# Transposed-key staging: a third PSUM bank and a new split of the copies between the Scalar and Vector engines

A Trainium2 kernel in raw Bass, reviewed for correctness before it was run.

## The reference

~~~python
import numpy as np
import jax
import jax.numpy as jnp
def _softmax(x, axis=-1):
    return jax.nn.softmax(x, axis=axis)
def _gelu(x):
    return jax.nn.gelu(x, approximate=True)
def _silu(x):
    return jax.nn.silu(x)
def _sigmoid(x):
    return jax.nn.sigmoid(x)
def _layernorm(x, axis=-1, eps=1e-05):
    m = jnp.mean(x, axis=axis, keepdims=True)
    v = jnp.var(x, axis=axis, keepdims=True)
    return (x - m) / jnp.sqrt(v + eps)
def _scatter_add(tgt, idx, src, axis=0):
    return tgt.at[idx].add(src)
def _segment_sum(src, seg, n):
    return jax.ops.segment_sum(src, seg, n)
kernel_name = 'mk_rec_standalone_d1_rec_r8_ef249e'
def setup_inputs(seed: int=0):
    np.random.seed(seed)
    _w = jnp.asarray
    def _rec_inputs():
        import jax
        import jax.numpy as jnp
        _rk = jax.random.key(seed)
        r_q = -9.80646e-05 + 1.00041 * jax.random.normal(jax.random.fold_in(_rk, 1), (2048, 128), jnp.float32)
        r_k = -9.97791e-05 + 0.999858 * jax.random.normal(jax.random.fold_in(_rk, 2), (2048, 200, 128), jnp.float32)
        r_mask = jax.random.randint(jax.random.fold_in(_rk, 3), (2048, 200), 0, 2, jnp.int32)
        return (r_q, r_k, r_mask)
    r_q, r_k, r_mask = _rec_inputs()
    def _L0_rec_setup():
        import jax, jax.numpy as jnp
        import numpy as np
        B, L, D, H = (512, 200, 128, 64)
        NEG = -1000000000.0
        key = jax.random.key(seed)
        ks = jax.random.split(key, 6)
        q = jax.random.normal(ks[0], (B, D), dtype=jnp.float32)
        k = jax.random.normal(ks[1], (B, L, D), dtype=jnp.float32)
        mask = jax.random.randint(ks[2], (B, L), 0, 2, dtype=jnp.int32)
        W1 = jax.random.normal(ks[3], (4 * D, H), dtype=jnp.float32) * (1.0 / np.sqrt(4 * D))
        b1 = jnp.zeros((H,), dtype=jnp.float32)
        alpha = jnp.full((1,), 0.25, dtype=jnp.float32)
        W2 = jax.random.normal(ks[4], (H, 1), dtype=jnp.float32) * (1.0 / np.sqrt(H))
        b2 = jnp.zeros((1,), dtype=jnp.float32)
        return {'q': q, 'k': k, 'mask': mask, 'W1': W1, 'b1': b1, 'alpha': alpha, 'W2': W2, 'b2': b2}
    _L0_rec_all = _L0_rec_setup()
    _L0_rec_in = {k: v for k, v in _L0_rec_all.items() if k in ('W1', 'b1', 'alpha', 'W2', 'b2')}
    del _L0_rec_all
    return {'r_q': r_q, 'r_k': r_k, 'r_mask': r_mask, 'L0_rec_W1': _L0_rec_in['W1'], 'L0_rec_b1': _L0_rec_in['b1'], 'L0_rec_alpha': _L0_rec_in['alpha'], 'L0_rec_W2': _L0_rec_in['W2'], 'L0_rec_b2': _L0_rec_in['b2']}
def reference(r_q, r_k, r_mask, L0_rec_W1, L0_rec_b1, L0_rec_alpha, L0_rec_W2, L0_rec_b2):
    import jax
    import jax.numpy as jnp
    def _L0_rec_ref(q, k, mask, W1, b1, alpha, W2, b2):
        import jax, jax.numpy as jnp
        import numpy as np
        B, L, D, H = (512, 200, 128, 64)
        NEG = -1000000000.0
        qe = jnp.broadcast_to(q[:, None, :], k.shape)
        feat = jnp.concatenate([qe, k, qe - k, qe * k], axis=-1)
        h = feat @ W1 + b1
        h = jnp.where(h >= 0, h, alpha[0] * h)
        a = (h @ W2 + b2)[..., 0]
        a = jnp.where(mask == 0, jnp.float32(NEG), a)
        w = jax.nn.softmax(a, axis=-1)
        return jnp.einsum('bl,bld->bd', w, k)
    y = _L0_rec_ref(r_q, r_k, r_mask, L0_rec_W1, L0_rec_b1, L0_rec_alpha, L0_rec_W2, L0_rec_b2)
    return y
_drawn_inputs = setup_inputs
def setup_inputs(seed=0):
    import zlib
    import numpy as np
    out = dict(_drawn_inputs(seed))
    spreads = {'L0_rec_b1': (0.0, 0.275)}
    factors = {}
    for name, (base, spread) in spreads.items():
        noise = np.random.default_rng([zlib.crc32(name.encode()), seed]).standard_normal(out[name].shape)
        drawn = base * np.exp(spread * noise) if base else spread * noise
        out[name] = jnp.asarray(drawn.astype(out[name].dtype))
    for name, factor in factors.items():
        out[name] = (out[name] * factor).astype(out[name].dtype)
    return out
~~~

## The kernel before

This version passed the check below.

~~~python
from contextlib import ExitStack
import concourse.bass as bass
from concourse import mybir
F32 = mybir.dt.float32
I32 = mybir.dt.int32
ALU = mybir.AluOpType
ACT = mybir.ActivationFunctionType
AX_X = mybir.AxisListType.X
P = 128
B, L, D, H = 2048, 200, 128, 64
SUB = 16
KP = P // SUB
J = L // KP
TILES = B // SUB
GT = 4
GB = GT * SUB
GROUPS = TILES // GT
SLOTS = 8
LAG = 5
PAIRS = SUB // 2
PHASES = 4
BATCH = 4
BATCHES = [(j, min(j + BATCH, J)) for j in range(0, J, BATCH)]
NB = len(BATCHES)
QUADS = 4
QP = P // QUADS
HALF_Q = QP // 2
NEG = -1000000000.0
JV = 10
POOL_CUTS = [JV] + [JV + (J - JV) * q // (PHASES - 1) for q in range(PHASES)]
EVEN, ODD = (NB + 1) // 2, NB // 2
def ge(eng, sem, value):
    if not isinstance(value, int) or value > 0:
        eng.wait_ge(sem, value)
def run_steps(eng, step):
    for s in range(SLOTS):
        step(0, s)
    with eng.Fori(1, TILES // SLOTS - 1) as it:
        for s in range(SLOTS):
            step(it, s)
    for n in range(TILES - SLOTS, TILES + LAG + 1):
        step(n // SLOTS, n % SLOTS)
def tile_at(it, s, back=0):
    at = s - back
    return it * SLOTS + at, at % SLOTS, it * (SLOTS // GT) + at // GT, at % GT
def round_of(it, s, back=0):
    return it + (s - back) // SLOTS
def inside(n, least, end):
    return not isinstance(n, int) or least <= n < end
def attention_pooling(nc, r_q, r_k, r_mask, W1, b1, alpha, W2, b2, out):
    k_tiles = r_k.rearrange("(n b) (i j) d -> n (b i) (j d)", b=SUB, i=KP)
    mask_rows = r_mask.rearrange("(g s c w) l -> g c s w l", s=GT, c=QUADS, w=SUB // QUADS)
    out_rows = out.rearrange("(g s p) d -> g p s d", s=GT, p=SUB)
    probs_dram = nc.dram_tensor("probs_scratch", [2, P, L], F32, kind="Internal").ap()
    probs_tiles = probs_dram.rearrange("x (c h s w) (i j) -> x h s c (w i) j", c=QUADS, h=2, s=GT, i=KP)[:, 0]
    with ExitStack() as ctx:
        def sb(name, shape, dt=F32):
            return ctx.enter_context(nc.sbuf_tensor(name, shape, dt))
        def ps(name, shape):
            return ctx.enter_context(nc.psum_tensor(name, shape, F32))
        def sem(name):
            return ctx.enter_context(nc.semaphore(name))
        keys = sb("keys", [P, SLOTS, J * D])
        keysT = sb("keysT", [P, 2, J * P])
        weff = sb("weff", [P, 2, SUB, H])
        weff_q = sb("weff_q", [P, SUB, H])
        hidden = sb("hidden", [P, 2, PAIRS // 2, L])
        act = sb("act", [P, 2, PAIRS // 2, L])
        masks = sb("masks", [P, 2, L], I32)
        masked = sb("masked", [P, 2, L], I32)
        logits = sb("logits", [P, L])
        expd = sb("expd", [P, L])
        probs = sb("probs", [P, 2, L])
        probs_k = sb("probs_k", [P, 2, GT, J])
        pool_w = sb("pool_w", [P, 2, J - JV, SUB])
        parts = sb("parts", [P, 2, D])
        products = sb("products", [P, JV * D])
        parts_v = sb("parts_v", [P, 2, D])
        pooled = sb("pooled", [SUB, 2, GT * D])
        neg_max = sb("neg_max", [P, 1])
        exp_sum = sb("exp_sum", [P, 1])
        inv_sum = sb("inv_sum", [P, 1])
        ident = sb("ident", [P, P])
        own_b = sb("own_b", [P, SUB])
        quad_b = sb("quad_b", [P, SUB])
        neg = sb("neg", [P, L])
        q_sb = sb("q_sb", [P, B // P, D])
        qT = sb("qT", [P, B])
        w1 = sb("w1", [P, 4, H])
        wq_f = sb("wq_f", [P, H])
        wk_f = sb("wk_f", [P, H])
        wp_f = sb("wp_f", [P, H])
        wsum = sb("wsum", [P, 2, H])
        al = sb("al", [P, 1])
        sgn2 = sb("sgn2", [P, 1])
        sgn = sb("sgn", [P, 1])
        b1c = sb("b1c", [P, 1])
        b1s = sb("b1s", [P, 1])
        b2c = sb("b2c", [P, 1])
        w2c = sb("w2c", [P, 1])
        w2win = sb("w2win", [P, 2 * HALF_Q - 2])
        bias = sb("bias", [P, B // 2])
        trP = [ps(f"trP{x}", [P, BATCH * P]) for x in range(2)]
        hP = [ps(f"hP{x}", [P, 512]) for x in range(2)]
        scoreP = ps("scoreP", [P, 512])
        partP = ps("partP", [P, 512])
        pooledP = ps("pooledP", [P, 512])
        keys_in = [sem(f"keys_in{x}") for x in range(SLOTS)]
        mask_in = [sem(f"mask_in{x}") for x in range(2)]
        params_in = sem("params_in")
        consts_done = sem("consts_done")
        consts_base = sem("consts_base")
        zeroed = sem("zeroed")
        fold = sem("fold")
        qT_trans = sem("qT_trans")
        qT_done = sem("qT_done")
        bias_mm = sem("bias_mm")
        setup_done = sem("setup_done")
        trans_done = sem("trans_done")
        keysT_even = sem("keysT_even")
        keysT_odd = sem("keysT_odd")
        products_done = sem("products_done")
        parts_v_done = sem("parts_v_done")
        weffq_done = sem("weffq_done")
        weff_done = sem("weff_done")
        main_done = sem("main_done")
        hidden_done = sem("hidden_done")
        act_done = sem("act_done")
        score_done = sem("score_done")
        logits_read = sem("logits_read")
        mask_ready = sem("mask_ready")
        logits_masked = sem("logits_masked")
        max_done = sem("max_done")
        exp_done = sem("exp_done")
        inv_done = sem("inv_done")
        probs_done = sem("probs_done")
        probs_out = sem("probs_out")
        probs_in = [sem(f"probs_in{x}") for x in range(2 * GT)]
        poolw_done = sem("poolw_done")
        part_done = sem("part_done")
        parts_done = sem("parts_done")
        pooled_done = sem("pooled_done")
        pooled_moved = sem("pooled_moved")
        out_done = [sem(f"out_done{x}") for x in range(2)]
        PARAMS = 9 * 16
        CONSTS = 4 + QUADS + 2
        block = ctx.enter_context(nc.Block())
        @block.sync
        def _(sp):
            def load_keys(n, s):
                sp.dma_start(keys[:, s, :], k_tiles[n]).then_inc(keys_in[s], 16)
            def load_mask(g, x):
                for c in range(QUADS):
                    sp.dma_start(masks[QP * c:QP * c + HALF_Q, x, :],
                                 mask_rows[g, c]).then_inc(mask_in[x], 16)
            sp.dma_start(w1[:], W1.rearrange("(c p) h -> p c h", p=P)).then_inc(params_in, 16)
            sp.dma_start(al[:], alpha.rearrange("(a b) -> a b", b=1).broadcast_to([P, 1])).then_inc(params_in, 16)
            sp.dma_start(b2c[:], b2.rearrange("(a b) -> a b", b=1).broadcast_to([P, 1])).then_inc(params_in, 16)
            for r in range(2):
                sp.dma_start(b1c[H * r:H * r + H, :], b1.rearrange("(a b) -> a b", b=1)).then_inc(params_in, 16)
                sp.dma_start(w2c[H * r:H * r + H, :], W2).then_inc(params_in, 16)
            q_v = r_q.rearrange("(t p) d -> p t d", p=P)
            load_keys(0, 0)
            for h in range(2):
                sp.dma_start(q_sb[:, 8 * h:8 * h + 8, :], q_v[:, 8 * h:8 * h + 8, :]).then_inc(params_in, 16)
            for n in range(1, SLOTS):
                load_keys(n, n)
                if n == 2:
                    sp.wait_ge(zeroed, 1)
                    load_mask(0, 0)
                    load_mask(1, 1)
            def step(it, s):
                n = tile_at(it, s)[0]
                if s % GT == 2 and inside(n, GT, TILES - GT):
                    g, x = tile_at(it, s)[2] + 1, (s // GT + 1) % 2
                    ge(sp, mask_ready, g - 1)
                    sp.wait_ge(zeroed, 1)
                    load_mask(g, x)
                if inside(n, LAG, TILES - SLOTS + LAG):
                    ge(sp, products_done, n - LAG + 1)
                    ge(sp, part_done, n - LAG + 1)
                    load_keys(n - LAG + SLOTS, (s - LAG) % SLOTS)
                if (s - LAG - 1) % GT == GT - 1 and inside(n, LAG + GT, TILES + LAG + 1):
                    g, x = tile_at(it, s, LAG + 1)[2], (s - LAG - 1) % SLOTS // GT
                    ge(sp, pooled_moved, g + 1)
                    sp.dma_start(out_rows[g], pooled[:, x, :].rearrange("p (s d) -> p s d", s=GT)
                                 ).then_inc(out_done[x], 16)
            run_steps(sp, step)
            for x in range(2):
                sp.wait_ge(out_done[x], 16 * (GROUPS // 2))
        @block.gpsimd
        def _(pool):
            g_ = nc.gpsimd
            g_.memset(ident[:], 0.0).then_inc(consts_base, 1)
            g_.memset(own_b[:], 1.0).then_inc(consts_base, 1)
            g_.memset(quad_b[:], 0.0).then_inc(consts_base, 1)
            g_.memset(neg[:], NEG).then_inc(consts_done, 1)
            pool.wait_ge(consts_base, 3)
            g_.affine_select(out=ident[:], in_=ident[:], compare_op=ALU.not_equal, fill=1.0, base=0,
                             pattern=[[-1, P]], channel_multiplier=1).then_inc(consts_done, 1)
            g_.affine_select(out=own_b[:], in_=own_b[:], compare_op=ALU.is_ge, fill=0.0, base=0,
                             pattern=[[-KP, SUB]], channel_multiplier=1).then_inc(consts_base, 1)
            pool.wait_ge(consts_base, 4)
            g_.affine_select(out=own_b[:], in_=own_b[:], compare_op=ALU.is_ge, fill=0.0, base=KP - 1,
                             pattern=[[KP, SUB]], channel_multiplier=-1).then_inc(consts_done, 1)
            for c in range(QUADS):
                if c:
                    pool.wait_ge(consts_base, 4 + c)
                g_.affine_select(out=quad_b[:], in_=quad_b[:], compare_op=ALU.not_equal, fill=1.0,
                                 base=-QP * c, pattern=[[-1, SUB]], channel_multiplier=1
                                 ).then_inc(consts_base if c < QUADS - 1 else consts_done, 1)
            pool.wait_ge(setup_done, 1)
            def weights(n, x):
                if isinstance(n, int):
                    q_n = qT[:, n * SUB:(n + 1) * SUB]
                else:
                    q_n = qT[:, bass.ds(n * SUB, SUB)]
                ge(pool, weff_done, n)
                g_.tensor_tensor(weff_q[:], q_n.unsqueeze(2).broadcast_to([P, SUB, H]),
                                 wp_f[:].unsqueeze(1).broadcast_to([P, SUB, H]), ALU.mult
                                 ).then_inc(weffq_done, 1)
                ge(pool, weffq_done, n + 1)
                ge(pool, main_done, (n - 1) * PHASES)
                g_.tensor_tensor(weff[:, x, :, :], weff_q[:], wk_f[:].unsqueeze(1).broadcast_to([P, SUB, H]),
                                 ALU.add).then_inc(weff_done, 1)
            weights(0, 0)
            def step(it, s):
                n = tile_at(it, s)[0]
                if inside(n, LAG, TILES + LAG):
                    m, ms, _, sg = tile_at(it, s, LAG)
                    x = ms // GT % 2
                    pool.wait_ge(probs_in[GT * x + sg], (round_of(it, s, LAG) + 1) * 16)
                    ge(pool, part_done, m - 1)
                    g_.tensor_tensor(pool_w[:, ms % 2, :, :],
                                     probs_k[:, x, sg, JV:J].unsqueeze(2).broadcast_to([P, J - JV, SUB]),
                                     own_b[:].unsqueeze(1).broadcast_to([P, J - JV, SUB]), ALU.mult
                                     ).then_inc(poolw_done, 1)
                if inside(n, 0, TILES - 1):
                    weights(n + 1, (s + 1) % 2)
            run_steps(pool, step)
        @block.scalar
        def _(act_e):
            a_ = nc.scalar
            act_e.wait_ge(setup_done, 1)
            def hidden_pairs(n, s, q):
                ge(act_e, main_done, n * PHASES + q + 1)
                for k in range(2):
                    u = 2 * q + k
                    a, v = u // (PAIRS // 2), u % (PAIRS // 2)
                    if v == 0:
                        ge(act_e, act_done, 2 * n + a - 1)
                    if isinstance(n, int):
                        bias_u = bias[:, n * PAIRS + u:n * PAIRS + u + 1]
                    else:
                        bias_u = bias[:, bass.ds(n * PAIRS + u, 1)]
                    a_.activation(hidden[:, a, v, :], hP[q % 2][:, k * L:(k + 1) * L], ACT.Identity,
                                  bias=bias_u).then_inc(hidden_done, 1)
            def move_batch(n, s, b):
                if b == 0:
                    ge(act_e, main_done, (n - 1) * PHASES)
                ge(act_e, trans_done, n * NB + b + 1)
                j0, j1 = BATCHES[b]
                a_.activation(keysT[:, s % 2, j0 * P:j1 * P], trP[(s * NB + b) % 2][:, 0:(j1 - j0) * P],
                              ACT.Copy).then_inc(keysT_even, 1)
            for b in range(0, NB, 2):
                move_batch(0, 0, b)
            def step(it, s):
                n = tile_at(it, s)[0]
                if inside(n, LAG + 1, TILES + LAG + 1):
                    m, ms, _, _ = tile_at(it, s, LAG + 1)
                    ge(act_e, part_done, m + 1)
                    ge(act_e, pooled_done, m - 1)
                    a_.activation(parts[:, ms % 2, :], partP[:, 0:D], ACT.Copy).then_inc(parts_done, 1)
                for q in range(PHASES):
                    if inside(n, 0, TILES - 1):
                        move_batch(n + 1, (s + 1) % SLOTS, 2 * q)
                    scored = s % GT == 0 and inside(n, GT, TILES + 1)
                    g, x = tile_at(it, s, GT)[2], (s // GT + 1) % 2
                    if q == 2 and scored:
                        ge(act_e, poolw_done, (g - 1) * GT)
                        ge(act_e, products_done, (g - 1) * GT)
                        ge(act_e, probs_done, g + 1)
                        act_e.dma_start(probs_dram[x], probs[:, x, :]).then_inc(probs_out, 16)
                    t = q + 1 if s % GT == 1 else 0
                    if (q == 3 and scored) or (t in range(1, GT) and inside(n, GT, TILES + GT)):
                        g, x = tile_at(it, s, GT)[2], (s // GT + 1) % 2
                        if t == 0:
                            ge(act_e, probs_out, (g + 1) * 16)
                        act_e.dma_start(probs_k[:, x, t, :], probs_tiles[x, t]
                                        ).then_inc(probs_in[GT * x + t], 16)
                    if q == 1 and scored:
                        ge(act_e, max_done, g + 1)
                        ge(act_e, probs_done, g)
                        a_.activation(expd[:], logits[:], ACT.Exp, bias=neg_max[:], accum_out=exp_sum[:]
                                      ).then_inc(exp_done, 1)
                    if inside(n, 0, TILES):
                        hidden_pairs(n, s, q)
                    if q == 2 and (s - LAG - 1) % GT == GT - 1 and inside(n, LAG + GT, TILES + LAG + 1):
                        _, ms, g, _ = tile_at(it, s, LAG + 1)
                        x = ms // GT % 2
                        ge(act_e, pooled_done, (g + 1) * GT)
                        ge(act_e, out_done[x], round_of(it, s, LAG + 1) * 16)
                        a_.activation(pooled[:, x, :], pooledP[0:SUB, :], ACT.Copy).then_inc(pooled_moved, 1)
            run_steps(act_e, step)
        @block.vector
        def _(dve):
            v_ = nc.vector
            v_.memset(scoreP[:], 0.0)
            v_.memset(partP[:], 0.0)
            v_.memset(w2win[:], 0.0).then_inc(fold, 1)
            v_.memset(masks[:].rearrange("p a l -> p (a l)"), 0).then_inc(zeroed, 1)
            dve.wait_ge(params_in, PARAMS)
            v_.tensor_scalar(sgn2[:], al[:], 1.0, 2.0, ALU.is_le, ALU.mult).then_inc(fold, 1)
            v_.tensor_tensor(wsum[:, 0, :], w1[:, 0, :], w1[:, 2, :], ALU.add).then_inc(fold, 1)
            v_.tensor_tensor(wsum[:, 1, :], w1[:, 1, :], w1[:, 2, :], ALU.subtract).then_inc(fold, 1)
            dve.wait_ge(fold, 4)
            v_.tensor_scalar(sgn[:], sgn2[:], 1.0, None, ALU.subtract).then_inc(fold, 1)
            dve.wait_ge(fold, 5)
            v_.tensor_scalar(wq_f[:], wsum[:, 0, :], sgn[:], None, ALU.mult)
            v_.tensor_scalar(wk_f[:], wsum[:, 1, :], sgn[:], None, ALU.mult)
            v_.tensor_scalar(wp_f[:], w1[:, 3, :], sgn[:], None, ALU.mult)
            v_.tensor_scalar(b1s[:], b1c[:], sgn[:], None, ALU.mult)
            for r in range(2):
                v_.tensor_scalar(w2win[H * r:H * r + H, HALF_Q - 2 + r:HALF_Q - 1 + r],
                                 w2c[H * r:H * r + H, :], sgn[H * r:H * r + H, :], None, ALU.mult
                                 ).then_inc(fold, 1)
            for t in range(B // P // BATCH):
                dve.wait_ge(qT_trans, t + 1)
                v_.tensor_copy(qT[:, t * BATCH * P:(t + 1) * BATCH * P], trP[t % 2][:]).then_inc(qT_done, 1)
            for c in range(2):
                dve.wait_ge(bias_mm, c + 1)
                v_.tensor_scalar(bias[:, c * 512:(c + 1) * 512], hP[c][:], b1s[:], None, ALU.add
                                 ).then_inc(fold, 1)
            dve.wait_ge(fold, 9)
            dve.wait_ge(consts_done, 4)
            v_.tensor_copy(sgn2[:], sgn[:]).then_inc(setup_done, 1)
            def move_batch(n, s, b):
                if b == 1:
                    ge(dve, main_done, (n - 1) * PHASES)
                ge(dve, trans_done, n * NB + b + 1)
                j0, j1 = BATCHES[b]
                v_.tensor_copy(keysT[:, s % 2, j0 * P:j1 * P], trP[(s * NB + b) % 2][:, 0:(j1 - j0) * P]
                               ).then_inc(keysT_odd, 1)
            def activate(n, s, a):
                ge(dve, hidden_done, (2 * n + a + 1) * (PAIRS // 2))
                ge(dve, score_done, 2 * n + a - 1)
                h_ = hidden[:, a, :, :].rearrange("p v l -> p (v l)")
                v_.scalar_tensor_tensor(act[:, a, :, :].rearrange("p v l -> p (v l)"), h_, al[:], h_,
                                        ALU.mult, ALU.max).then_inc(act_done, 1)
            def mask_scores(g, x):
                ge(dve, score_done, (g + 1) * (2 * GT))
                ge(dve, exp_done, g)
                v_.tensor_scalar(logits[:].rearrange("p (i j) -> p j i", i=KP),
                                 scoreP[:, 0:L].rearrange("p (j i) -> p j i", i=KP), b2c[:], None, ALU.add
                                 ).then_inc(logits_read, 1)
                dve.wait_ge(consts_done, 1)
                ge(dve, logits_read, g + 1)
                ge(dve, mask_ready, g + 1)
                v_.copy_predicated(logits[:], masked[:, x, :], neg[:]).then_inc(logits_masked, 1)
                ge(dve, logits_masked, g + 1)
                v_.tensor_reduce(neg_max[:], logits[:], AX_X, ALU.max, negate=True).then_inc(max_done, 1)
            def normalise(g, x):
                ge(dve, exp_done, g + 1)
                v_.reciprocal(inv_sum[:], exp_sum[:]).then_inc(inv_done, 1)
                ge(dve, inv_done, g + 1)
                ge(dve, probs_out, (g - 1) * 16)
                v_.tensor_scalar(probs[:, x, :], expd[:], inv_sum[:], None, ALU.mult).then_inc(probs_done, 1)
            for b in range(1, NB, 2):
                move_batch(0, 0, b)
            def multiply(it, s):
                m, ms, _, sg = tile_at(it, s, LAG)
                x = ms // GT
                dve.wait_ge(probs_in[GT * x + sg], (round_of(it, s, LAG) + 1) * 16)
                dve.wait_ge(keys_in[ms], (round_of(it, s, LAG) + 1) * 16)
                ge(dve, parts_v_done, m)
                v_.tensor_tensor(products[:].rearrange("p (j d) -> p j d", d=D),
                                 keys[:, ms, 0:JV * D].rearrange("p (j d) -> p j d", d=D),
                                 probs_k[:, x, sg, 0:JV].unsqueeze(2).broadcast_to([P, JV, D]), ALU.mult
                                 ).then_inc(products_done, 1)
            def add_products(m, ms):
                ge(dve, products_done, m + 1)
                ge(dve, pooled_done, m - 1)
                v_.tensor_reduce(parts_v[:, ms % 2, :], products[:].rearrange("p (j d) -> p d j", d=D),
                                 AX_X, ALU.add).then_inc(parts_v_done, 1)
            def step(it, s):
                n = tile_at(it, s)[0]
                scored = s % GT == 0 and inside(n, GT, TILES + 1)
                g, x = tile_at(it, s, GT)[2], (s // GT + 1) % 2
                for q in range(PHASES):
                    if 2 * q + 1 < NB and inside(n, 0, TILES - 1):
                        move_batch(n + 1, (s + 1) % SLOTS, 2 * q + 1)
                    if q == 0 and scored:
                        mask_scores(g, x)
                    if inside(n, LAG, TILES + LAG):
                        if q == (2 if scored else 0):
                            multiply(it, s)
                        if q == 2 and not scored:
                            add_products(*tile_at(it, s, LAG)[:2])
                    if q == 1 and scored:
                        normalise(g, x)
                    if q % 2 and inside(n, 0, TILES):
                        activate(n, s, q // 2)
                    if q == 2 and s % GT == 1 and inside(n, 0, TILES):
                        dve.wait_ge(mask_in[s // GT], (it + 1) * (16 * QUADS))
                        ge(dve, logits_masked, tile_at(it, s)[2] - 1)
                        v_.tensor_scalar(masked[:, s // GT, :], masks[:, s // GT, :], 0, None, ALU.is_equal
                                         ).then_inc(mask_ready, 1)
                    if q == 3 and scored and inside(n, LAG, TILES + LAG):
                        add_products(*tile_at(it, s, LAG)[:2])
            run_steps(dve, step)
        @block.tensor
        def _(pe):
            t_ = nc.tensor
            pe.wait_ge(params_in, PARAMS)
            pe.wait_ge(consts_done, 4)
            for t in range(B // P):
                if t % BATCH == 0 and t >= 2 * BATCH:
                    pe.wait_ge(qT_done, t // BATCH - 1)
                mm = t_.transpose(trP[t // BATCH % 2][:, t % BATCH * P:(t % BATCH + 1) * P], q_sb[:, t, :],
                                  ident[:])
                if t % BATCH == BATCH - 1:
                    mm.then_inc(qT_trans, 1)
            pe.wait_ge(fold, 7)
            pe.wait_ge(qT_done, B // P // BATCH)
            for c in range(2):
                for r in range(2):
                    mm = t_.matmul(hP[c][H * r:H * r + H, :], wq_f[:],
                                   qT[:, 1024 * c:1024 * (c + 1)].rearrange("p (n c a r) -> p r n a c", c=QUADS, a=2, r=2)[:, r],
                                   start=True, stop=True)
                mm.then_inc(bias_mm, 1)
            def transpose_batch(n, s, rnd, b):
                if b == 0:
                    pe.wait_ge(keys_in[s], (rnd + 1) * 16)
                if b == 0:
                    ge(pe, keysT_odd, n * ODD)
                elif b == 1 or b % 2 == 0:
                    ge(pe, keysT_even, n * EVEN + b // 2)
                else:
                    ge(pe, keysT_odd, n * ODD + b // 2)
                j0, j1 = BATCHES[b]
                for j in range(j0, j1):
                    mm = t_.transpose(trP[(s * NB + b) % 2][:, (j - j0) * P:(j - j0 + 1) * P],
                                      keys[:, s, j * D:(j + 1) * D], ident[:])
                mm.then_inc(trans_done, 1)
            def first_layer(n, s, q):
                if q == 0:
                    ge(pe, keysT_even, (n + 1) * EVEN)
                    ge(pe, keysT_odd, (n + 1) * ODD)
                    ge(pe, weff_done, n + 1)
                ge(pe, hidden_done, 2 * (n * PHASES + q - 1))
                kT = keysT[:, s % 2, :].rearrange("p (j c) -> p j c", j=J)
                for k in range(2):
                    for r in range(2):
                        b = 4 * (2 * (q % 2) + k) + 2 * (q // 2) + r
                        mm = t_.matmul(hP[q % 2][H * r:H * r + H, k * L:(k + 1) * L], weff[:, s % 2, b, :],
                                       kT[:, :, b * KP:(b + 1) * KP], start=True, stop=True)
                mm.then_inc(main_done, 1)
            def second_layer(n, s, g, a):
                ge(pe, act_done, 2 * n + a + 1)
                if s % GT == 0 and a == 0:
                    ge(pe, logits_read, g)
                t = 2 * (s % GT) + a
                for c in range(QUADS):
                    mm = t_.matmul(scoreP[QP * c:QP * c + HALF_Q, 0:L],
                                   w2win[:, HALF_Q - 2 - 2 * t:2 * HALF_Q - 2 - 2 * t],
                                   act[:, a, c, :], start=(t == 0), stop=(t == 2 * GT - 1))
                mm.then_inc(score_done, 1)
            def pool_keys(m, ms, q):
                if q == 1:
                    ge(pe, poolw_done, m + 1)
                    ge(pe, parts_done, m)
                for j in range(POOL_CUTS[q], POOL_CUTS[q + 1]):
                    c = (j - JV) % QUADS
                    mm = t_.matmul(partP[QP * c:QP * c + SUB, 0:D], pool_w[:, ms % 2, j - JV, :],
                                   keys[:, ms, j * D:(j + 1) * D], start=(j - JV < QUADS),
                                   stop=(j + QUADS >= J))
                if q == PHASES - 1:
                    mm.then_inc(part_done, 1)
            def add_parts(m, ms, g):
                ge(pe, parts_done, m + 1)
                if ms % GT == 0:
                    ge(pe, pooled_moved, g)
                sums = pooledP[0:SUB, (ms % GT) * D:(ms % GT + 1) * D]
                t_.matmul(sums, quad_b[:], parts[:, ms % 2, :], start=True, stop=False)
                ge(pe, parts_v_done, m + 1)
                t_.matmul(sums, own_b[:], parts_v[:, ms % 2, :], start=False, stop=True
                          ).then_inc(pooled_done, 1)
            pe.wait_ge(setup_done, 1)
            for b in range(NB):
                transpose_batch(0, 0, 0, b)
            def step(it, s):
                n = tile_at(it, s)[0]
                for q in range(PHASES):
                    if inside(n, 0, TILES - 1):
                        for b in range(2 * q, min(2 * q + 2, NB)):
                            transpose_batch(n + 1, (s + 1) % SLOTS, round_of(it, s, -1), b)
                    if q == 1 and inside(n, 1, TILES + 1):
                        second_layer(n - 1, (s - 1) % SLOTS, tile_at(it, s, 1)[2], 1)
                    if q == 3 and inside(n, 0, TILES):
                        second_layer(n, s, tile_at(it, s)[2], 0)
                    if inside(n, 0, TILES):
                        first_layer(n, s, q)
                    if q == 1 and inside(n, LAG + 1, TILES + LAG + 1):
                        add_parts(*tile_at(it, s, LAG + 1)[:3])
                    if q > 0 and inside(n, LAG, TILES + LAG):
                        pool_keys(n - LAG, (s - LAG) % SLOTS, q)
            run_steps(pe, step)
_INS = ["r_q", "r_k", "r_mask", "L0_rec_W1", "L0_rec_b1", "L0_rec_alpha", "L0_rec_W2", "L0_rec_b2"]
def kernel(**inputs):
    import numpy as np
    import concourse.bacc as bacc
    from concourse.bass_utils import run_bass_kernel_spmd
    nc = bacc.Bacc("TRN2", target_bir_lowering=False, num_devices=1)
    arrays, args = {}, []
    for name in _INS:
        a = np.ascontiguousarray(inputs[name])
        arrays[f"in_{name}"] = a
        args.append(nc.dram_tensor(f"in_{name}", a.shape, mybir.dt.from_np(a.dtype), kind="ExternalInput").ap())
    args.append(nc.dram_tensor("out_rows", (B, D), F32, kind="ExternalOutput").ap())
    attention_pooling(nc, *args)
    r = run_bass_kernel_spmd(nc, [arrays], core_ids=[0])
    return r.results[0]["out_rows"]
~~~

## The change

Each key tile is transposed on the Tensor engine in seven batches that pass through PSUM banks `trP` and are copied into `keysT`. The change gives this staging three banks instead of two, under a fixed table `BANK`, so that transposes can run further ahead of the copies. It also moves copies off the Vector engine: the Scalar engine takes batches 0 to 5 and the Vector engine only the short batch 6. The Tensor engine's wait before each batch is derived from `BANK`, `BY_SCALAR` and `BY_VECTOR`, on the renamed counters `keysT_scalar` and `keysT_vector`.

~~~diff
--- before.py
+++ after.py
@@ -27,9 +27,11 @@
 HALF_Q = QP // 2
 NEG = -1000000000.0
 JV = 10
 POOL_CUTS = [JV] + [JV + (J - JV) * q // (PHASES - 1) for q in range(PHASES)]
-EVEN, ODD = (NB + 1) // 2, NB // 2
+BANK = [0, 1, 2, 0, 1, 2, 1]
+BY_VECTOR = [6]
+BY_SCALAR = [b for b in range(NB) if b not in BY_VECTOR]
 def ge(eng, sem, value):
     if not isinstance(value, int) or value > 0:
         eng.wait_ge(sem, value)
 def run_steps(eng, step):
@@ -99,9 +101,9 @@
         b2c = sb("b2c", [P, 1])
         w2c = sb("w2c", [P, 1])
         w2win = sb("w2win", [P, 2 * HALF_Q - 2])
         bias = sb("bias", [P, B // 2])
-        trP = [ps(f"trP{x}", [P, BATCH * P]) for x in range(2)]
+        trP = [ps(f"trP{x}", [P, BATCH * P]) for x in range(3)]
         hP = [ps(f"hP{x}", [P, 512]) for x in range(2)]
         scoreP = ps("scoreP", [P, 512])
         partP = ps("partP", [P, 512])
         pooledP = ps("pooledP", [P, 512])
@@ -116,10 +118,10 @@
         qT_done = sem("qT_done")
         bias_mm = sem("bias_mm")
         setup_done = sem("setup_done")
         trans_done = sem("trans_done")
-        keysT_even = sem("keysT_even")
-        keysT_odd = sem("keysT_odd")
+        keysT_scalar = sem("keysT_scalar")
+        keysT_vector = sem("keysT_vector")
         products_done = sem("products_done")
         parts_v_done = sem("parts_v_done")
         weffq_done = sem("weffq_done")
         weff_done = sem("weff_done")
@@ -255,15 +257,15 @@
                         bias_u = bias[:, bass.ds(n * PAIRS + u, 1)]
                     a_.activation(hidden[:, a, v, :], hP[q % 2][:, k * L:(k + 1) * L], ACT.Identity,
                                   bias=bias_u).then_inc(hidden_done, 1)
             def move_batch(n, s, b):
-                if b == 0:
+                if b == BY_SCALAR[0]:
                     ge(act_e, main_done, (n - 1) * PHASES)
                 ge(act_e, trans_done, n * NB + b + 1)
                 j0, j1 = BATCHES[b]
-                a_.activation(keysT[:, s % 2, j0 * P:j1 * P], trP[(s * NB + b) % 2][:, 0:(j1 - j0) * P],
-                              ACT.Copy).then_inc(keysT_even, 1)
-            for b in range(0, NB, 2):
+                a_.activation(keysT[:, s % 2, j0 * P:j1 * P], trP[BANK[b]][:, 0:(j1 - j0) * P],
+                              ACT.Copy).then_inc(keysT_scalar, 1)
+            for b in BY_SCALAR:
                 move_batch(0, 0, b)
             def step(it, s):
                 n = tile_at(it, s)[0]
                 if inside(n, LAG + 1, TILES + LAG + 1):
@@ -272,9 +274,11 @@
                     ge(act_e, pooled_done, m - 1)
                     a_.activation(parts[:, ms % 2, :], partP[:, 0:D], ACT.Copy).then_inc(parts_done, 1)
                 for q in range(PHASES):
                     if inside(n, 0, TILES - 1):
-                        move_batch(n + 1, (s + 1) % SLOTS, 2 * q)
+                        for b in BY_SCALAR:
+                            if b // 2 == q:
+                                move_batch(n + 1, (s + 1) % SLOTS, b)
                     scored = s % GT == 0 and inside(n, GT, TILES + 1)
                     g, x = tile_at(it, s, GT)[2], (s // GT + 1) % 2
                     if q == 2 and scored:
                         ge(act_e, poolw_done, (g - 1) * GT)
@@ -334,14 +338,14 @@
             dve.wait_ge(fold, 9)
             dve.wait_ge(consts_done, 4)
             v_.tensor_copy(sgn2[:], sgn[:]).then_inc(setup_done, 1)
             def move_batch(n, s, b):
-                if b == 1:
+                if b == BY_VECTOR[0]:
                     ge(dve, main_done, (n - 1) * PHASES)
                 ge(dve, trans_done, n * NB + b + 1)
                 j0, j1 = BATCHES[b]
-                v_.tensor_copy(keysT[:, s % 2, j0 * P:j1 * P], trP[(s * NB + b) % 2][:, 0:(j1 - j0) * P]
-                               ).then_inc(keysT_odd, 1)
+                v_.tensor_copy(keysT[:, s % 2, j0 * P:j1 * P], trP[BANK[b]][:, 0:(j1 - j0) * P]
+                               ).then_inc(keysT_vector, 1)
             def activate(n, s, a):
                 ge(dve, hidden_done, (2 * n + a + 1) * (PAIRS // 2))
                 ge(dve, score_done, 2 * n + a - 1)
                 h_ = hidden[:, a, :, :].rearrange("p v l -> p (v l)")
@@ -364,9 +368,9 @@
                 v_.reciprocal(inv_sum[:], exp_sum[:]).then_inc(inv_done, 1)
                 ge(dve, inv_done, g + 1)
                 ge(dve, probs_out, (g - 1) * 16)
                 v_.tensor_scalar(probs[:, x, :], expd[:], inv_sum[:], None, ALU.mult).then_inc(probs_done, 1)
-            for b in range(1, NB, 2):
+            for b in BY_VECTOR:
                 move_batch(0, 0, b)
             def multiply(it, s):
                 m, ms, _, sg = tile_at(it, s, LAG)
                 x = ms // GT
@@ -386,10 +390,12 @@
                 n = tile_at(it, s)[0]
                 scored = s % GT == 0 and inside(n, GT, TILES + 1)
                 g, x = tile_at(it, s, GT)[2], (s // GT + 1) % 2
                 for q in range(PHASES):
-                    if 2 * q + 1 < NB and inside(n, 0, TILES - 1):
-                        move_batch(n + 1, (s + 1) % SLOTS, 2 * q + 1)
+                    if inside(n, 0, TILES - 1):
+                        for b in BY_VECTOR:
+                            if b // 2 == q:
+                                move_batch(n + 1, (s + 1) % SLOTS, b)
                     if q == 0 and scored:
                         mask_scores(g, x)
                     if inside(n, LAG, TILES + LAG):
                         if q == (2 if scored else 0):
@@ -430,23 +436,22 @@
                 mm.then_inc(bias_mm, 1)
             def transpose_batch(n, s, rnd, b):
                 if b == 0:
                     pe.wait_ge(keys_in[s], (rnd + 1) * 16)
-                if b == 0:
-                    ge(pe, keysT_odd, n * ODD)
-                elif b == 1 or b % 2 == 0:
-                    ge(pe, keysT_even, n * EVEN + b // 2)
-                else:
-                    ge(pe, keysT_odd, n * ODD + b // 2)
+                last = [x for x in range(-NB, b) if BANK[x % NB] == BANK[b]][-1]
+                by = BY_VECTOR if last % NB in BY_VECTOR else BY_SCALAR
+                tile = n if last >= 0 else n - 1
+                ge(pe, keysT_vector if by is BY_VECTOR else keysT_scalar,
+                   tile * len(by) + by.index(last % NB) + 1)
                 j0, j1 = BATCHES[b]
                 for j in range(j0, j1):
                     mm = t_.transpose(trP[(s * NB + b) % 2][:, (j - j0) * P:(j - j0 + 1) * P],
                                       keys[:, s, j * D:(j + 1) * D], ident[:])
                 mm.then_inc(trans_done, 1)
             def first_layer(n, s, q):
                 if q == 0:
-                    ge(pe, keysT_even, (n + 1) * EVEN)
-                    ge(pe, keysT_odd, (n + 1) * ODD)
+                    ge(pe, keysT_scalar, (n + 1) * len(BY_SCALAR))
+                    ge(pe, keysT_vector, (n + 1) * len(BY_VECTOR))
                     ge(pe, weff_done, n + 1)
                 ge(pe, hidden_done, 2 * (n * PHASES + q - 1))
                 kT = keysT[:, s % 2, :].rearrange("p (j c) -> p j c", j=J)
                 for k in range(2):
~~~

## The check

The check is the build for the chip, then a run in the instruction-level simulator with its race detector on. The run must end, and the outputs must be finite and agree with the reference within bounds. The ways it can end:

A. it passes
B. a data race: two accesses to the same memory (SBUF, PSUM or DRAM) that nothing orders, a PSUM bank conflict among them
C. a semaphore race: a wait that different increments can meet, or an increment or clear that is not ordered with a wait and can change what the wait sees
D. deadlock or hang: instructions wait on each other for ever, whether the build finds the cycle, the simulator stops, or the run times out
E. NaN or inf turns up in an output or on the way
F. wrong values: finite, but they differ from the reference by more than the check allows
G. a read of memory that was never written or still holds another tile's data, or an access out of bounds
H. the build refuses the kernel: no space, an operand or instruction that the hardware rules do not allow, or a check of the builder such as low-precision accumulation
I. the chip stops the program with an error

## The review, before the run

**Space and build.** `trP` takes three banks of [128, 512] fp32, `hP` two, and `scoreP`, `partP` and `pooledP` one each. That makes 8 banks of 2 KiB, which exactly fills PSUM. J = 25 and BATCH = 4 give NB = 7, matching the seven entries of `BANK`. The indices are Python integers, and symbolic tile numbers reach only the wait values. Nothing here should stop the build.

**Counts.** The Scalar engine increments `keysT_scalar` 6 times per tile and the Vector engine increments `keysT_vector` once. `first_layer` waits for `(n + 1) * len(BY_SCALAR)` and `(n + 1) * len(BY_VECTOR)`, which is right. For tile n the waits derived in `transpose_batch` are:
- b0: scalar 6n-2
- b1: vector n
- b2: scalar 6n
- b3: scalar 6n+1
- b4: scalar 6n+2
- b5: scalar 6n+3
- b6: scalar 6n+5

Each is the copy that frees bank `BANK[b]`, so the wait table is correct for a writer that follows `BANK`.

**Deadlock.** In phase q the Tensor engine issues batches 2q and 2q+1 before `first_layer(n, s, q)`. The copies sit at the same phase, ahead of `hidden_pairs` and `activate`. Batch 6 at q = 3 needs batch 4's copy, made at q = 2. No cycle was found.

**`keysT` reuse.** Each copying engine waits `main_done >= 4(n-1)` before its first batch of a tile (`BY_SCALAR[0]`, `BY_VECTOR[0]`). This covers the two-slot buffer.

**Setup use of `trP`.** The q transposes use banks 0 and 1 only. The Tensor engine waits `qT_done >= 4` and then `setup_done`, so those banks are free before keys arrive. Nothing in setup writes `trP[2]`.

**`trP` in the steady path: the place that deserves the least trust.** Both readers now use `trP[BANK[b]]`. The writer still says `t_.transpose(trP[(s * NB + b) % 2][:, ...`. The waits and the reads follow the new table, while the writes follow the old alternation.

For tile 0, s = 0:

| b | written | read | wait before the write |
|---|---|---|---|
| 0 | 0 | 0 | none |
| 1 | 1 | 1 | none |
| 2 | 0 | 2 | scalar 0, skipped by `ge` |
| 3 | 1 | 0 | scalar 1 |
| 4 | 0 | 1 | scalar 2 |
| 5 | 1 | 2 | scalar 3 |
| 6 | 0 | 1 | scalar 5 |

Batch 2 is the first break. For b = 2, `last` is -2, so `tile` is -1 and the value is -6 + 5 + 1 = 0. No wait is emitted. The Tensor engine then overwrites `trP[0]`.

The Scalar engine reads `trP[0]` for batch 0 after `trans_done >= 1`, and its completion is `keysT_scalar = 1`. Neither batch 1 nor batch 2 makes the Tensor engine wait for that. The write of batch 2 and the read of batch 0 touch the same bank, partitions and columns with no order between them. The PSUM page of the Trainium skill says such an overlap in one bank and quadrant is a collision that the hardware does not arbitrate.

Batch 3 repeats it in `trP[1]`: it waits for scalar 1, but batch 1's copy is scalar 2. Odd s swaps the two banks, so the mismatch continues.

**What would follow.** The Scalar engine's copy of batch 2 reads `trP[2]`, which no instruction ever writes. That copy waits `trans_done >= 3`, which only the last transpose of batch 2 supplies. The unordered write into `trP[0]` therefore comes earlier than the unwritten read. If the detector only caught accesses that overlap in simulated time, the Scalar engine might finish batch 0 during batch 1's transposes. The unwritten read could then surface first.

**Untouched.** The softmax path, masks, pooling and output DMAs are unchanged. Numerics are not altered by design.

Chances: A 1%, B 80%, C 1%, D 1%, E 6%, F 2%, G 8%, H 1%, I 0%.

Forecast: B

## The result

The version failed with a data race.

~~~text
PsumBankConflict: PSUM bank conflict (core 0): Activation READ(trP0) and the earlier PE WRITE(trP0) both use PSUM bank 0, partitions 0-31, and nothing orders them: the earlier instruction is PE instruction #32 and engine Activation is only synchronized with PE instructions through #24. Two engines may not access one 2048-byte PSUM bank within the same 32-partition quadrant at the same time, reads included and whether or not their bytes overlap (here partitions 0-127 on PE and 0-127 on Activation): the bank is one single-ported RAM per partition and the hardware does not arbitrate. On trn2 the NEFF runs to completion and NRT reports TRAINIUM_NC_ERROR_TYPE_PSUM_COLLISION (NRT_EXEC_COMPLETED_WITH_ERR, code 1004), a colliding read can return corrupted data and a colliding Activation or DVE write is mostly dropped; measured for every pairing of a PE write, an Activation read or write and a DVE read or write in one block, clean across quadrants and across banks. Order the two with a semaphore wait, or put them on different banks. (neuron-cc's scheduler fences such pairs, in a pass concourse does not run; Tile serializes the accesses to each PSUM bank.)
Prior Instruction I-2836 :  PE Matmult out=[dt.float32@trP0_set+384:[[512, 128], [1, 128]]] in=[dt.float32@ident_set:[[128, 128], [1, 128]], dt.float32@keys_set+1408:[[25600, 128], [1, 128]]] start_tensor_calc=True stop_tensor_calc=True is_transpose=True tile_size=(128, 128) tile_position=(0, 0)  update:S[trans_done]++1
Current Instruction I-612 : ACT Activation wait:S[trans_done]>=1 out=[dt.float32@keysT_set:[[6400, 128], [1, 512]]] in=[dt.float32@trP0_set:[[512, 128], [1, 512]], 0, 1, 0] func=ActivationFunctionType.Copy  update:S[keysT_scalar]++1
~~~

## The repair

A later version passed the same check. Against the failing version:

~~~diff
--- before.py
+++ after.py
@@ -26,7 +26,7 @@
 QP = P // QUADS
 HALF_Q = QP // 2
 NEG = -1000000000.0
-JV = 10
+JV = 13
 POOL_CUTS = [JV] + [JV + (J - JV) * q // (PHASES - 1) for q in range(PHASES)]
 BANK = [0, 1, 2, 0, 1, 2, 1]
 BY_VECTOR = [6]
@@ -285,6 +285,13 @@
                         ge(act_e, products_done, (g - 1) * GT)
                         ge(act_e, probs_done, g + 1)
                         act_e.dma_start(probs_dram[x], probs[:, x, :]).then_inc(probs_out, 16)
+                    if q == 1 and scored:
+                        ge(act_e, max_done, g + 1)
+                        ge(act_e, probs_done, g)
+                        a_.activation(expd[:], logits[:], ACT.Exp, bias=neg_max[:], accum_out=exp_sum[:]
+                                      ).then_inc(exp_done, 1)
+                    if inside(n, 0, TILES):
+                        hidden_pairs(n, s, q)
                     t = q + 1 if s % GT == 1 else 0
                     if (q == 3 and scored) or (t in range(1, GT) and inside(n, GT, TILES + GT)):
                         g, x = tile_at(it, s, GT)[2], (s // GT + 1) % 2
@@ -292,13 +299,6 @@
                             ge(act_e, probs_out, (g + 1) * 16)
                         act_e.dma_start(probs_k[:, x, t, :], probs_tiles[x, t]
                                         ).then_inc(probs_in[GT * x + t], 16)
-                    if q == 1 and scored:
-                        ge(act_e, max_done, g + 1)
-                        ge(act_e, probs_done, g)
-                        a_.activation(expd[:], logits[:], ACT.Exp, bias=neg_max[:], accum_out=exp_sum[:]
-                                      ).then_inc(exp_done, 1)
-                    if inside(n, 0, TILES):
-                        hidden_pairs(n, s, q)
                     if q == 2 and (s - LAG - 1) % GT == GT - 1 and inside(n, LAG + GT, TILES + LAG + 1):
                         _, ms, g, _ = tile_at(it, s, LAG + 1)
                         x = ms // GT % 2
@@ -406,13 +406,13 @@
                         normalise(g, x)
                     if q % 2 and inside(n, 0, TILES):
                         activate(n, s, q // 2)
+                    if q == 3 and scored and inside(n, LAG, TILES + LAG):
+                        add_products(*tile_at(it, s, LAG)[:2])
                     if q == 2 and s % GT == 1 and inside(n, 0, TILES):
                         dve.wait_ge(mask_in[s // GT], (it + 1) * (16 * QUADS))
                         ge(dve, logits_masked, tile_at(it, s)[2] - 1)
                         v_.tensor_scalar(masked[:, s // GT, :], masks[:, s // GT, :], 0, None, ALU.is_equal
                                          ).then_inc(mask_ready, 1)
-                    if q == 3 and scored and inside(n, LAG, TILES + LAG):
-                        add_products(*tile_at(it, s, LAG)[:2])
             run_steps(dve, step)
         @block.tensor
         def _(pe):
@@ -444,7 +444,7 @@
                    tile * len(by) + by.index(last % NB) + 1)
                 j0, j1 = BATCHES[b]
                 for j in range(j0, j1):
-                    mm = t_.transpose(trP[(s * NB + b) % 2][:, (j - j0) * P:(j - j0 + 1) * P],
+                    mm = t_.transpose(trP[BANK[b]][:, (j - j0) * P:(j - j0 + 1) * P],
                                       keys[:, s, j * D:(j + 1) * D], ident[:])
                 mm.then_inc(trans_done, 1)
             def first_layer(n, s, q):
@@ -499,16 +499,16 @@
                     if inside(n, 0, TILES - 1):
                         for b in range(2 * q, min(2 * q + 2, NB)):
                             transpose_batch(n + 1, (s + 1) % SLOTS, round_of(it, s, -1), b)
-                    if q == 1 and inside(n, 1, TILES + 1):
-                        second_layer(n - 1, (s - 1) % SLOTS, tile_at(it, s, 1)[2], 1)
-                    if q == 3 and inside(n, 0, TILES):
-                        second_layer(n, s, tile_at(it, s)[2], 0)
                     if inside(n, 0, TILES):
                         first_layer(n, s, q)
                     if q == 1 and inside(n, LAG + 1, TILES + LAG + 1):
                         add_parts(*tile_at(it, s, LAG + 1)[:3])
                     if q > 0 and inside(n, LAG, TILES + LAG):
                         pool_keys(n - LAG, (s - LAG) % SLOTS, q)
+                    if q == 0 and inside(n, 1, TILES + 1):
+                        second_layer(n - 1, (s - 1) % SLOTS, tile_at(it, s, 1)[2], 1)
+                    if q == 3 and inside(n, 0, TILES):
+                        second_layer(n, s, tile_at(it, s)[2], 0)
             run_steps(pe, step)
 _INS = ["r_q", "r_k", "r_mask", "L0_rec_W1", "L0_rec_b1", "L0_rec_alpha", "L0_rec_W2", "L0_rec_b2"]
 def kernel(**inputs):
~~~

## Which parts matter

Each of these was run through the same check:

- only the part of the repair at lines 29 to 29 (from `JV = 10`) of the failing version: failed with a data race, as before
- only the part of the repair at lines 288 to 288 (from `t = q + 1 if s % GT == 1 else 0`) of the failing version: failed with a data race, as before
- only the part of the repair at lines 295 to 409 (from `if q == 1 and scored:`) of the failing version: failed with a data race, as before
- only the part of the repair at lines 414 to 415 (from `if q == 3 and scored and inside(n, LAG, TILES + LAG):`) of the failing version: failed with a data race, as before
- only the part of the repair at lines 447 to 447 (from `mm = t_.transpose(trP[(s * NB + b) % 2][:, (j - j0) * P:(j - j0 + 1) *`) of the failing version: passed the check
- only the part of the repair at lines 502 to 512 (from `if q == 1 and inside(n, 1, TILES + 1):`) of the failing version: failed with a data race, as before

## Why

**The fault.** The change gives each batch of transposed keys a bank through `BANK = [0, 1, 2, 0, 1, 2, 1]`. Both copies were moved to it: they read `trP[BANK[b]][:, 0:(j1 - j0) * P]`. The Tensor engine's wait is also derived from it, through `last = [x for x in range(-NB, b) if BANK[x % NB] == BANK[b]][-1]`. The transpose itself still writes `trP[(s * NB + b) % 2]`. Waits and reads follow one bank map, and writes follow another.

**The arithmetic, tile 0 (n = 0, s = 0).** Batch 0 writes bank (0·7 + 0) % 2 = 0, and batch 1 writes bank 1. Batch 2 writes bank (0·7 + 2) % 2 = 0 again.

Its wait is computed for bank 2. `last` is -2 (batch 5 of the tile before), so `tile` is -1 and the value is -1·6 + 5 + 1 = 0. `ge` emits no wait for 0. Batch 1's wait value is also 0, so nothing makes the Tensor engine wait for the copy of batch 0.

The old code waited here on `ge(pe, keysT_even, n * EVEN + b // 2)`, that is for 1, which was the copy of batch 0.

**The message.** The Tensor write reads `keys_set+1408`. 1408 / 128 = 11, so j = 11, the last transpose of batch 2 in slot 0. It writes `trP0_set+384`, the fourth block of bank 0.

The Scalar instruction waits for `S[trans_done]>=1` and writes `keysT_set` from offset 0. That is the copy of batch 0, tile 0.

The instruction numbers fit a count of transposes and matmuls only: 16 transposes of q plus 4 bias matmuls make 20. Batch 0 ends at 24, batch 1 at 28 and batch 2 at 32. The wait for `trans_done >= 1` covers the Tensor engine through #24. The overwrite at #32 lies beyond it, and no wait holds the Tensor engine back.

**What removes it.** The part at line 447 alone passed the check:

`mm = t_.transpose(trP[BANK[b]][:, (j - j0) * P:(j - j0 + 1) * P],`

Batch 2 now goes to bank 2, which nothing used before it in tile 0. Batch 3 reuses bank 0 after scalar 1, the copy of batch 0. Batch 4 reuses bank 1 after scalar 2, the copy of batch 1.

Across tiles, batch 0 waits for scalar 6n - 2 (batch 3 of the tile before), batch 1 for vector n (batch 6) and batch 2 for scalar 6n (batch 5). Each wait names the copy that frees the bank about to be written.

This is a cure and not a silencing. The write takes the bank that its wait frees and its copy reads, and the run's outputs agreed with the reference.

**What has nothing to do with it.** The new `JV`, the pieces of the reordering in the Scalar and Vector steps, and the move of `second_layer` each still failed with a data race when applied alone.

**What is not settled.** "As before" does not show whether those partial runs named the same pair of instructions. The run stopped at this conflict, so later effects of the mismatch were not reached. One is that `trP[2]` is copied although no instruction writes it. Keeping the two-bank writes with the old waits would need the old reads and also the old even and odd split of the copies, because the old waits count copies in that split.

## On a chip

It would do harm on a chip. The PSUM page of the Trainium skill says two engines in one bank and quadrant at once are not arbitrated: the run ends with status 1004 and a colliding read mostly returns wrong data. By the code the values are wrong even without an overlap in time, since copies take banks that their batch was not written to; the chip itself was not run.

## The review in hindsight

The review was right, down to the write of batch 2 against the copy of batch 0. The deciding step was to stop treating the wait table as the proof. It first found the waits "correct for a writer that follows `BANK`", and then looked at the writer, which "still says `t_.transpose(trP[(s * NB + b) % 2][:, ...`". The table of bank written, bank read and wait before the write then showed that batch 2 returns to bank 0 with its wait skipped by `ge`.

The review left open that the read of the unwritten `trP[2]` might surface first, should the detector only see accesses that overlap in simulated time. The message settles that: it judges by what each engine is synchronized with ("only synchronized with PE instructions through #24"). No real flaw is visible.

## What to carry to other kernels

When a change gives a buffer a new slot map, list every expression that picks the slot: the writer, each reader, and the wait that frees it. All must use the same map; waits that are correct for the new map need not protect the slot that is written while the writer keeps the old one. Work the first trip out with numbers and note which waits a helper such as `ge` drops for values of 0 or less. For PSUM, an unordered write and read of one bank and quadrant by two engines is a conflict whichever bytes they touch.
